# A change to a kernel

A Trainium2 kernel in raw Bass. Each change is traced through the code before it is run; then its result is given, and at the end why.

## The inputs

The reference program's inputs, by name, type and shape:

~~~text
x: float32 [1, 1024, 128]
ctx_1024: float32 [1, 6404, 128]
mask_BxSxS2_bk1: bool [1, 1024, 6404]
L0_xattn_Wq: float32 [128, 128]
L0_xattn_bq: float32 [128]
L0_xattn_Wk: float32 [128, 128]
L0_xattn_bk: float32 [128]
L0_xattn_Wv: float32 [128, 128]
L0_xattn_bv: float32 [128]
L0_xattn_Wo: float32 [128, 128]
L0_xattn_bo: float32 [128]
L0_ffn_gate_w: float32 [8, 128]
L0_ffn_w1: float32 [512, 8, 128]
L0_ffn_b1: float32 [8, 512]
L0_ffn_w2: float32 [128, 8, 512]
L0_ffn_b2: float32 [8, 128]
~~~

## The kernel

This version passes the check below. Parts that the changes do not touch are left out, as marked.

~~~python
import concourse.bass as bass
from concourse import mybir
from contextlib import ExitStack
F32 = mybir.dt.float32
BF16 = mybir.dt.bfloat16
# ... lines 6 to 11 stand in the diff
P = 128
S, D, H = 1024, 128, 16
HD = D // H
S2 = 6404
E, F = 8, 512
QT = S // P
FT = F // P
T = -(-S2 // P)
PAD = T * P - S2
KW = T * P
SCALE = float(HD) ** -0.5
BIG = 2.0 ** 100
# ... lines 24 to 29 stand in the diff
BOUND = 40.0
CTX_CUTS = [(1, 12), (12, 24), (24, 36), (36, T)]
SHIFT_ROW = 96
def build(nc, x, ctx_in, mask, Wq, bq, Wk, bk, Wv, bv, Wo, bo, gate_w, w1, b1, w2, b2, out):
    with ExitStack() as es:
        def sb(name, shape, dt):
            return es.enter_context(nc.sbuf_tensor(name, shape, dt))
        def sem(name):
# ... lines 38 to 43 stand in the diff
        arenaA = sb("arenaA", [P, 4096], F32)
        arenaB = sb("arenaB", [P, 4, 1024], F32)
        qS = sb("qS", [P, H, S], BF16)
        arenaC = sb("arenaC", [P, 1664], F32)
        wT = sb("wT", [P, 4, D], F32)
# ... lines 49 to 55 stand in the diff
        brow = sb("brow", [1, 4, D], F32)
        ones = sb("ones", [P, 512], F32)
        ident = sb("ident", [P, P], F32)
        identb = sb("identb", [P, P], BF16)
        nbig = sb("nbig", [P, P], BF16)
        maskT = sb("maskT", [P, 2, S], BF16)
        stat = sb("stat", [P, 5, QT], F32)
        keys = sb("keys", [P, 2, H, P], BF16)
        vcur = sb("vcur", [P, H, 32], F32)
        cnt4 = sb("cnt4", [P, 2, T], F32)
        tcol = sb("tcol", [64, 5], F32)
        headsel = sb("headsel", [P, H], BF16)
        bkcol = sb("bkcol", [P, 1], F32)
        norms = sb("norms", [H, 4], F32)
# ... lines 70 to 95 left out
        fold = w1T[:, :, :, :].rearrange("p e a d -> p (e a d)")[:, KW // 4:KW // 4 + T // 3 * D]
# ... lines 97 to 100 left out
        g1 = arenaC[:, 1601:1649].rearrange("p (a t) -> p a t", a=6)
# ... lines 102 to 104 left out
        kparts = arenaC[:, 1152:1344].bitcast(BF16).rearrange("p (c k) -> p c k", c=3)
        kres = arenaC[:, 640:768].rearrange("p (a k) -> p a k", a=1)
        s2row = arenaC[0:1, 768:896]
        vnext = arenaC[:, 896:1024]
        mbf = arenaC[:, 0:512].bitcast(BF16).rearrange("p (t k) -> p t k", t=QT)
        accU = arenaA[:, :].rearrange("p (g q) -> p g q", g=4)
        masks_f32 = mask_u8[:, :, :].rearrange("p t k -> p (t k)").bitcast(F32)
        w1raw = masks_f32[:, 8192:12288].rearrange("p (a e d) -> p a e d", a=4, e=E)
# ... lines 113 to 119 stand in the diff
        sq2 = after[:, 5120:6144].rearrange("p (t d) -> p t d", d=D)
        g = after[:, 5120:5888].rearrange("p (a b) -> p a b", a=12)
# ... lines 122 to 129 stand in the diff
        b6 = bank[:, 6, :]
        sizes = bank[:, 4:6, :].rearrange("p a (t h) -> p (a t) h", h=H)
        names = ("x_in w_in row_in gate_in b1_in b2_in w1_in w2_in ctx_in ctxpad pad const ln sqrt xnT_ps xT_sb "
                 "q_ps q_sb qw qr qzero wt_ps wt_sb wtb_ps wtb_sb and_ cs_ps cs_sb pl_ps pl_sb plan_ready m_cb "
# ... lines 134 to 144 stand in the diff
            sp.dma_start(x_sb[:, :, :], x.rearrange("a (p t) d -> p (a t) d", t=QT)).then_inc(s["x_in"], 16)
            for i, w in enumerate((Wq, Wk, Wv, Wo)):
                sp.dma_start(wraw[:, i, :], w).then_inc(s["w_in"], 16)
            sp.dma_start(bkcol[:, :], bk.rearrange("(n a) -> n a", a=1)).then_inc(s["row_in"], 16)
            for i, b in enumerate((bq, bk, bv, bo)):
                sp.dma_start(brow[0:1, i, :], b.rearrange("(a n) -> a n", a=1)).then_inc(s["row_in"], 16)
            c = ctx_in[0, P - PAD:S2, :].rearrange("(t p) d -> p t d", p=P)
            for k, (t0, t1) in enumerate(CTX_CUTS):
                sp.dma_start(ctx_sb[:, t0:t1, :], c[:, t0 - 1:t1 - 1, :]).then_inc(ctx_in_s[k], 16)
            m = mask.rearrange("a (p t) k -> p (a t) k", t=QT)
            for t in range(QT):
                sp.dma_start(mask_u8[:, t, PAD:KW], m[:, t, :]).then_inc(mask_in[t], 16)
            sp.wait_ge(s["q_sb"], 4)
            sp.dma_start(qparts_dram.rearrange("c p q -> p c q"), qparts[:, :, :]).then_inc(s["qw"], 16)
            sp.wait_ge(s["qw"], 16)
            sp.wait_ge(s["qzero"], 2)
# ... lines 161 to 163 left out
            def key_rows(i, chain, written, read, used, per_tile):
                sp.wait_ge(chain, i * 4 + 4)
                sp.dma_start(kparts_dram.rearrange("c p k -> p c k"), kparts[:, :, :]).then_inc(written, 16)
                sp.wait_ge(written, i * 16 + 16)
                sp.sem_inc(s["sp_at"], 1)
                sp.wait_ge(used, i * per_tile + 1)
                sp.sem_inc(s["sp_at"], 1)
# ... lines 171 to 173 left out
            sp.wait_ge(s["plan_ready"], 1)
            n = sp.value_load(plan[0:1, 64:65], min_val=1, max_val=T)
            partial = sp.value_load(plan[0:1, 66:67], min_val=0, max_val=T)
            sp.wait_ge(s["kzero"], 1)
            sp.wait_ge(s["bias"], 1)
            sp.dma_start(keys[SHIFT_ROW:SHIFT_ROW + 1, :, :, :].rearrange("p b h k -> p (b h k)").rearrange("a (p k) -> a p k", p=P), shift_fill[:, :]).then_inc(s["kshift"], 16)
            general = sp.value_load(plan[0:1, 65:66], min_val=0, max_val=1)
            with sp.If(general):
                with sp.Fori(0, n + 1) as i:
                    key_rows(i, s["m_kch"], s["m_kw"], s["m_kr"], s["m_qk"], 16)
                sp.wait_ge(s["m_kr"], n * 48 + 48)
                sp.sem_inc(s["sp_at"], 1)
                for c in range(3):
                    sp.wait_ge(s["m_finsb"], 1)
                    sp.dma_start(qS[SHIFT_ROW + c:SHIFT_ROW + 1 + c, :, :].rearrange("a h (t q) -> a (h t) q", q=P),
                                 mpT[:, c, :]).then_inc(s["shift"], 16)
            with sp.Fori(0, n + 1) as i:
                key_rows(i, s["kch"], s["kw"], s["kr"], s["qk"], 16)
            sp.wait_ge(s["mb"], partial + 1)
# ... lines 193 to 199 stand in the diff
        def _(pool):
            pool.dma_start(gate_raw[:, :], gate_w).then_inc(s["gate_in"], 16)
            pool.dma_start(b1_raw[:, :], b1).then_inc(s["b1_in"], 16)
            pool.dma_start(b2_sb[:, :], b2).then_inc(s["b2_in"], 16)
            nc.gpsimd.memset(ident[:, :], 0.0).then_inc(s["const"], 1)
            pool.wait_ge(s["const"], 1)
            nc.gpsimd.affine_select(out=ident[:, :], in_=ident[:, :], compare_op=ALU.not_equal, fill=1.0,
                                    base=0, pattern=[[-1, P]], channel_multiplier=1).then_inc(s["const"], 1)
            nc.gpsimd.memset(ones[:, :], 1.0).then_inc(s["const"], 1)
            pool.wait_ge(s["const"], 3)
            nc.gpsimd.tensor_copy(identb[:, :], ident[:, :]).then_inc(s["const"], 1)
# ... lines 211 to 213 left out
            nc.gpsimd.affine_select(out=nbig[:, :], in_=nbig[:, :], compare_op=ALU.not_equal, fill=-BIG,
                                    base=0, pattern=[[-1, P]], channel_multiplier=1).then_inc(s["const"], 1)
            nc.gpsimd.affine_select(out=tri[:, :], in_=tri[:, :], compare_op=ALU.is_gt, fill=0.0,
                                    base=0, pattern=[[1, 64]], channel_multiplier=-1).then_inc(s["const"], 1)
            nc.gpsimd.iota(iota_s[:, :], [[1, 64]], base=0, channel_multiplier=0,
                           allow_small_or_imprecise_dtypes=True).then_inc(s["const"], 1)
            nc.gpsimd.iota(iota_p[:, :], [[0, 1]], base=0, channel_multiplier=1,
                           allow_small_or_imprecise_dtypes=True).then_inc(s["const"], 1)
            nc.gpsimd.iota(iota_e[:, :], [[0, QT], [1, E]], base=0, channel_multiplier=0,
                           allow_small_or_imprecise_dtypes=True).then_inc(s["const"], 1)
# ... lines 224 to 230 left out
            nc.gpsimd.memset(keys[64:P, :, :, :].bitcast(F32), 0.0).then_inc(s["kzero"], 1)
            pool.wait_ge(s["kzero"], 1)
            nc.gpsimd.memset(vcur[:, :, :], 0.0).then_inc(s["vzero"], 1)
            pool.wait_ge(s["vzero"], 1)
# ... lines 235 to 240 left out
            nc.gpsimd.tensor_tensor(fold, cflat[:, 0:third], cflat[:, third:2 * third], ALU.add).then_inc(s["fold"], 1)
            pool.wait_ge(s["fold"], 1)
            nc.gpsimd.tensor_tensor(fold, fold, cflat[:, 2 * third:3 * third], ALU.add).then_inc(s["fold"], 1)
            w, k = T // 3, 2
            while w > 1:
                pool.wait_ge(s["fold"], k)
                if w % 2:
                    nc.gpsimd.tensor_tensor(fold[:, 0:D], fold[:, 0:D], fold[:, (w - 1) * D:w * D], ALU.add).then_inc(s["fold"], 1)
                    w, k = w - 1, k + 1
                    pool.wait_ge(s["fold"], k)
# ... lines 251 to 253 left out
                last.then_inc(s["fold"], 1)
            assert k == FOLD_STEPS
            pool.wait_ge(s["qw"], 16)
            nc.gpsimd.memset(arenaA[:, :], 0.0).then_inc(s["ac"], 1)
            pool.wait_ge(s["plan_ready"], 1)
            nc.gpsimd.memset(s2row[:, :], float(S2)).then_inc(s["s2"], 1)
            n = pool.value_load(plan[0:1, 64:65], min_val=1, max_val=T)
            def tile_in(i, cb, ct, mb, mask_used, per_tile, first):
                tile = pool.value_load(plan[0:1, bass.ds(i, 1)], min_val=0, max_val=T - 1)
                pool.wait_ge(ct, i + 1)
                nc.gpsimd.tensor_copy(cbuf[:, :], ctx_sb[:, bass.ds(tile, 1), :].rearrange("p a d -> p (a d)")).then_inc(cb, 1)
                if mb is None:
                    return
                pool.wait_ge(mask_used, i * per_tile + first)
                nc.gpsimd.tensor_copy(mbf[:, :, :], mask_u8[:, :, bass.ds(tile * P, P)]).then_inc(mb, 1)
            general = pool.value_load(plan[0:1, 65:66], min_val=0, max_val=1)
            with pool.If(general):
                with pool.Fori(0, n + 1) as i:
                    tile_in(i, s["m_cb"], s["m_ct"], s["m_mb"], s["m_qk"], 16, 17)
                pool.wait_ge(s["m_ct"], n + 2)
# ... lines 274 to 281 stand in the diff
                c[0] += 1
                ins.then_inc(done, 1)
                dve.wait_ge(done, c[0])
            mean, var, root, inv, t1 = (stat[:, k, :] for k in range(5))
            step(nc.vector.tensor_reduce(mean, xin, axis=AX.X, op=ALU.add))
            step(nc.vector.tensor_scalar(mean, mean, 1.0 / D, None, ALU.mult))
            step(nc.vector.tensor_tensor(xout, xin, mean.rearrange("p (t a) -> p t a", a=1).broadcast_to([P, QT, D]), ALU.subtract))
            step(nc.vector.tensor_tensor(scratch, xout, xout, ALU.mult))
            step(nc.vector.tensor_reduce(var, scratch, axis=AX.X, op=ALU.add))
            step(nc.vector.tensor_scalar(var, var, 1.0 / D, EPS, ALU.mult, ALU.add))
            dve.wait_ge(sqrt_done, 1)
            step(nc.vector.reciprocal(inv, root))
            step(nc.vector.tensor_tensor(t1, var, inv, ALU.mult))
# ... lines 295 to 297 left out
            nc.vector.tensor_tensor(xout, xout, inv.rearrange("p (t a) -> p t a", a=1).broadcast_to([P, QT, D]), ALU.mult).then_inc(done, 1)
        def parts3(dve, dst, src, res, chain, base):
            nc.vector.tensor_copy(dst[0], src).then_inc(chain, 1)
            dve.wait_ge(chain, base + 1)
            nc.vector.tensor_tensor(res[0], src, dst[0], ALU.subtract).then_inc(chain, 1)
            dve.wait_ge(chain, base + 2)
            nc.vector.tensor_copy(dst[1], res[0]).then_inc(chain, 1)
            dve.wait_ge(chain, base + 3)
            nc.vector.tensor_tensor(dst[2], res[0], dst[1], ALU.subtract).then_inc(chain, 1)
        @block.vector
        def _(dve):
# ... lines 309 to 317 left out
            nc.vector.tensor_reduce(headsel[:, :], identb[:, :].rearrange("p (h d) -> p h d", d=HD), axis=AX.X, op=ALU.max).then_inc(s["hs"], 1)
# ... lines 319 to 345 left out
            ob = or_acc.bitcast(U8).rearrange("p (t b) -> p t b", b=P)[:, :, 0:4]
            nc.vector.tensor_reduce(cnt4[:, 0, :], ab, axis=AX.X, op=ALU.add)
            nc.vector.tensor_reduce(cnt4[:, 1, :], ob, axis=AX.X, op=ALU.add).then_inc(s["pl_sb"], 1)
            dve.wait_ge(s["kn_ps"], CHUNKS)
            nc.vector.tensor_reduce(nmax[:, 0, :], sizes[:, T:T + QT, :].rearrange("p t h -> p h t"), axis=AX.X, op=ALU.max).then_inc(s["bd"], 1)
            nc.vector.tensor_reduce(nmax[:, 1, :], sizes[:, 0:T, :].rearrange("p t h -> p h t"), axis=AX.X, op=ALU.max).then_inc(s["bd"], 1)
            dve.wait_ge(s["pl_ps"], 1)
            nc.vector.tensor_scalar(tcol[0:T, 0:1], b6[0:T, 0:1], 255.0 * 4 * P - 0.5, None, ALU.is_lt)
            nc.vector.tensor_scalar(tcol[0:T, 1:2], b6[0:T, 1:2], 0.5, None, ALU.is_lt).then_inc(s["pl_sb"], 1)
            dve.wait_ge(s["pl_sb"], 2)
            nc.vector.tensor_tensor(tcol[0:T, 2:3], tcol[0:T, 0:1], tcol[0:T, 1:2], ALU.subtract).then_inc(s["pl_sb"], 1)
            dve.wait_ge(s["bd_ps"], 1)
            nc.vector.tensor_reduce(norms[:, 0:2], bank[0:H, 2, 0:2 * P].rearrange("p (a k) -> p a k", a=2), axis=AX.X, op=ALU.max).then_inc(s["bd"], 1)
            dve.wait_ge(s["bd"], 3)
            nc.vector.tensor_tensor(norms[:, 2:3], norms[:, 0:1], norms[:, 1:2], ALU.mult).then_inc(s["bd"], 1)
            dve.wait_ge(s["pl_ps"], 2)
            nc.vector.tensor_tensor(tcol[0:T, 3:4], b6[0:T, 4:5], tcol[0:T, 1:2], ALU.mult).then_inc(s["pl_sb"], 1)
            dve.wait_ge(s["pl_sb"], 4)
            nc.vector.scalar_tensor_tensor(tcol[0:T, 4:5], b6[0:T, 3:4], tcol[0:T, 2:3], tcol[0:T, 3:4], ALU.mult, ALU.add).then_inc(s["pl_sb"], 1)
            dve.wait_ge(s["pl_sb"], 5)
            nc.vector.tensor_scalar(hot[0:T, :], iota_s[0:T, :], tcol[0:T, 4:5], tcol[0:T, 0:1], ALU.is_equal, ALU.mult).then_inc(s["pl_sb"], 1)
            dve.wait_ge(s["bd_ps"], 2)
            nc.vector.tensor_reduce(bound[:, 0:1], bank[0:1, 4, 0:H], axis=AX.X, op=ALU.max).then_inc(s["bd"], 1)
# ... lines 369 to 372 left out
            dve.wait_ge(s["bd_sqrt"], 1)
            nc.vector.tensor_scalar(bound[:, 2:3], bound[:, 1:2], BOUND / SCALE, None, ALU.is_le).then_inc(s["bd"], 1)
            dve.wait_ge(s["bd"], 6)
            nc.vector.tensor_scalar(plan[0:1, 65:66], bound[:, 2:3], -1.0, 1.0, ALU.mult, ALU.add).then_inc(s["bd"], 1)
# ... lines 377 to 379 left out
            nc.vector.tensor_copy(shift_fill[:, :], bank[:, 4, 64:65].broadcast_to([P, 2 * H])).then_inc(s["bias"], 1)
# ... lines 381 to 388 left out
            with dve.If(general):
# ... lines 390 to 395 left out
                with dve.Fori(0, n) as i:
                    for u in range(16):
# ... lines 398 to 401 left out
                        nc.vector.tensor_reduce(tmax[:, 8 * hh:8 * hh + 8, t], bank[:, 2 * hh:2 * hh + 2, :].rearrange("p a (h k) -> p (a h) k", k=P),
                                                axis=AX.X, op=ALU.max).then_inc(s["m_red"], 1)
# ... lines 404 to 430 left out
            def mask_copy(i):
                dve.wait_ge(s["mt"], i + 2)
                nc.vector.tensor_copy(maskT[:, bass.ds(i % 2, 1), :], maskT_ps.rearrange("p (a q) -> p a q", a=1)).then_inc(s["mc"], 1)
            def value_copy():
                nc.vector.tensor_copy(vcur[:, :, 0:HD], vnext[:, :].rearrange("p (h d) -> p h d", d=HD)).then_inc(s["vc"], 1)
            def add(i, k):
                dve.wait_ge(s["pv"], i * 8 + k + 5)
                dve.wait_ge(s["ac"], i * 8 + k + 2)
                a = accU[:, k // 2, 512 * (k % 2):512 * (k % 2) + 512]
                nc.vector.tensor_tensor(a, bank[:, 4 + k % 2, :], a, ALU.add).then_inc(s["ac"], 1)
            dve.sem_inc(s["ac"], 1)
# ... lines 442 to 471 left out
            dve.wait_ge(s["ac"], n * 8 + 2)
            dve.sem_inc(s["dve_at"], 1)
# ... lines 474 to 479 left out
            for hf in range(2):
                dve.wait_ge(s["u_ps"], hf + 1)
# ... lines 482 to 491 left out
                nc.vector.scalar_tensor_tensor(weight, flag, float(S2), U[:, :, HD], ALU.mult, ALU.add).then_inc(s["u_dve"], 1)
# ... lines 493 to 500 left out
                nc.vector.tensor_tensor(cq, cq, over(inv), ALU.mult).then_inc(s["u_dve"], 1)
# ... lines 502 to 505 left out
            nc.vector.tensor_tensor(x2, x_sb[:, :, :], bank[:, 2:4, :].rearrange("p a (t d) -> p (a t) d", d=D), ALU.add).then_inc(s["x2s"], 1)
            dve.wait_ge(s["x2s"], 1)
            layer_norm(dve, x2, xn2, sq2, s["ln2"], s["sqrt2"])
            for k in range(2):
                dve.wait_ge(s["x2T_ps"], k + 1)
                nc.vector.tensor_copy(x2T[:, 512 * k:512 * k + 512], bank[:, k, :]).then_inc(s["x2T_sb"], 1)
            c = [0]
            def step(ins):
                c[0] += 1
                ins.then_inc(s["gt"], 1)
                dve.wait_ge(s["gt"], c[0])
            dve.wait_ge(s["lg"], 1)
            ge = [g[:, k, :].rearrange("p (t e) -> p t e", e=E) for k in range(12)]
            ie = iota_e[:, :].rearrange("p (t e) -> p t e", e=E)
            b8 = lambda a: a.rearrange("p (t a) -> p t a", a=1).broadcast_to([P, QT, E])
            lg = bank[:, 2, 0:QT * E].rearrange("p (t e) -> p t e", e=E)
            step(nc.vector.tensor_reduce(g1[:, 0, :], lg, axis=AX.X, op=ALU.max))
            step(nc.vector.tensor_tensor(ge[0], lg, b8(g1[:, 0, :]), ALU.subtract))
            dve.wait_ge(s["gtexp"], 1)
            step(nc.vector.tensor_reduce(g1[:, 1, :], ge[1], axis=AX.X, op=ALU.add))
            step(nc.vector.reciprocal(g1[:, 2, :], g1[:, 1, :]))
# ... lines 527 to 554 stand in the diff
            nc.scalar.activation(stat[:, 2, :], stat[:, 1, :], ACT.Sqrt).then_inc(s["sqrt"], 1)
            act.wait_ge(s["wt_ps"], 1)
# ... lines 557 to 563 stand in the diff
            nc.scalar.activation(bk_turned[:, :].rearrange("p (d h) -> p h d", h=H), brow[0:1, 1, :].rearrange("p (h d) -> p h d", d=HD), ACT.Copy).then_inc(s["wk_sb"], 1)
            act.wait_ge(s["q_sb"], 2)
            act.wait_ge(s["row_in"], 80)
            for k in range(2):
                nc.scalar.activation(squares[:, k, :], bank[:, 2 + k, :], ACT.Square).then_inc(s["sqr"], 1)
            for c in range(CHUNKS + 1):
                if c < CHUNKS:
                    w = min(512, KW - 512 * c)
                    act.wait_ge(s["cc_ps"], c + 1)
                    nc.scalar.activation(ctx_cT[:, c % 2, 0:w], bank[:, c % 2, 0:w], ACT.Copy).then_inc(s["cc_sb"], 1)
                if c >= 1:
                    w = min(512, KW - 512 * (c - 1))
                    act.wait_ge(s["kk_ps"], c)
                    if c < 3:
                        act.wait_ge(s["qn_ps"], 1)
                    else:
                        act.wait_ge(s["kn_ps"], c - 2)
                    nc.scalar.activation(squares[:, (c - 1) % 2, 0:w], bank[:, 6 + (c - 1) % 2, 0:w], ACT.Square, bias=bkcol[:, :]).then_inc(s["sqr"], 1)
            act.wait_ge(s["bd"], 5)
            nc.scalar.activation(bound[:, 1:2], bound[:, 0:1], ACT.Sqrt, scale=1.02).then_inc(s["bd_sqrt"], 1)
            act.wait_ge(s["plan_ready"], 1)
            n = act.value_load(plan[0:1, 64:65], min_val=1, max_val=T)
            act.sem_inc(s["ex"], 2)
            with act.Fori(0, n) as i:
                for u in range(16):
                    act.wait_ge(s["qk"], i * 16 + u + 18)
# ... lines 590 to 612 stand in the diff
            pe.wait_ge(s["const"], 11)
            pe.wait_ge(s["w_in"], 64)
            for i in range(4):
                last = nc.tensor.transpose(bank[:, 4, i * P:(i + 1) * P], wraw[:, i, :], ident[:, :])
            last.then_inc(s["wt_ps"], 1)
            pe.wait_ge(s["ln"], 12)
            for t in range(QT):
                last = nc.tensor.transpose(bank[:, t // 4, (t % 4) * P:(t % 4 + 1) * P], xn[:, t, :], ident[:, :])
                if t % 4 == 3:
                    last.then_inc(s["xnT_ps"], 1)
            pe.wait_ge(s["wt_sb"], 1)
# ... lines 624 to 635 left out
            pe.wait_ge(s["wt_sb"], 3)
            pe.wait_ge(s["hs"], 1)
            for k in range(2):
                pe.wait_ge(s["sqr"], k + 1)
                for t in range(4):
                    last = mm(sizes[:, T + 4 * k + t, :], squares[:, k, t * P:(t + 1) * P], headsel[:, :], start=True, stop=True)
            last.then_inc(s["qn_ps"], 1)
# ... lines 643 to 645 left out
            for c in range(CHUNKS + 2):
                if c < CHUNKS:
                    tiles = range(4 * c, min(4 * c + 4, T))
                    if c >= 2:
                        pe.wait_ge(s["cc_sb"], c - 1)
# ... lines 651 to 654 left out
                    last.then_inc(s["cc_ps"], 1)
                if 1 <= c <= CHUNKS:
                    w = min(512, KW - 512 * (c - 1))
                    pe.wait_ge(s["cc_sb"], c)
                    if c >= 3:
                        pe.wait_ge(s["sqr"], c)
                    mm(bank[:, 6 + (c - 1) % 2, 0:w], wT[:, 1, :], ctx_cT[:, (c - 1) % 2, 0:w], start=True, stop=True).then_inc(s["kk_ps"], 1)
                if c >= 2:
                    w = min(512, KW - 512 * (c - 2))
                    pe.wait_ge(s["sqr"], c + 1)
                    for t in range(w // P):
                        last = mm(sizes[:, 4 * (c - 2) + t, :], squares[:, (c - 2) % 2, t * P:(t + 1) * P], headsel[:, :], start=True, stop=True)
                    last.then_inc(s["kn_ps"], 1)
            pe.wait_ge(s["sqr"], CHUNKS + 2)
            pe.wait_ge(s["pl_sb"], 1)
            mm(b6[0:T, 0:1], cnt4[:, 0, :], ones[:, 0:1], start=True, stop=True)
            mm(b6[0:T, 1:2], cnt4[:, 1, :], ones[:, 0:1], start=True, stop=True).then_inc(s["pl_ps"], 1)
            pe.wait_ge(s["bd"], 2)
            nc.tensor.transpose(bank[0:H, 2, 0:P], nmax[:, 0, :], ident[:, :])
            nc.tensor.transpose(bank[0:H, 2, P:2 * P], nmax[:, 1, :], ident[:, :]).then_inc(s["bd_ps"], 1)
# ... lines 675 to 677 left out
            mm(b6[0:T, 4:5], ones[0:T, 0:T], tcol[0:T, 2:3], start=False, stop=True).then_inc(s["pl_ps"], 1)
            pe.wait_ge(s["bd"], 4)
            mm(bank[0:1, 4, 0:H], norms[:, 2:3], ident[0:H, 0:H], start=True, stop=True).then_inc(s["bd_ps"], 1)
# ... lines 681 to 683 left out
            mm(b6[0:1, 129:130], tcol[0:T, 2:3], ones[0:T, 0:1], start=True, stop=True).then_inc(s["pl_ps"], 1)
            pe.wait_ge(s["plan_ready"], 1)
            mm(bank[:, 4, 64:65], ones[0:1, 0:P], bound[0:1, 3:4], start=True, stop=True).then_inc(s["bd_row"], 1)
            pe.wait_ge(s["pl_sb"], 7)
            n = pe.value_load(plan[0:1, 64:65], min_val=1, max_val=T)
            def turn(i, cb, ct):
                pe.wait_ge(cb, i + 1)
                nc.tensor.transpose(b6[:, 0:P], cbuf[:, :], ident[:, :]).then_inc(ct, 1)
# ... lines 692 to 699 left out
            pe.wait_ge(s["wk_sb"], 2)
# ... lines 701 to 703 left out
            with pe.If(general):
                pe.sem_inc(s["m_ct"], 1)
                pe.sem_inc(s["m_qk"], 16)
# ... lines 707 to 733 left out
                pe.wait_ge(s["kones"], 1)
                pe.sem_inc(s["pe_at"], 1)
            pe.sem_inc(s["ct"], 1)
            pe.sem_inc(s["pv"], 4)
            pe.sem_inc(s["qk"], 16)
            pe.sem_inc(s["qk"], 1)
            pe.sem_inc(s["mt"], 1)
# ... lines 741 to 750 left out
            def values(i, k, half):
                if half == 0:
                    pe.wait_ge(s["ex"], i * 16 + 2 * k + 4)
                    pe.wait_ge(s["ac"], i * 8 + k + 1)
# ... lines 755 to 801 left out
            def sums_turn(half):
# ... lines 803 to 805 left out
                last.then_inc(s["u_ps"], 1)
            pe.wait_ge(s["ac"], n * 8 + 2)
            pe.wait_ge(s["vc"], n + 1)
            sums_turn(0)
            pe.wait_ge(s["fold"], FOLD_STEPS)
            pe.wait_ge(s["s2"], 1)
            mm(b6[:, 200:201], csum[:, :], ones[:, 0:1], start=True, stop=True).then_inc(s["cs_ps"], 1)
            pe.wait_ge(s["cs_sb"], 1)
            mm(b6[0:1, 256:384], csT[:, :], wT[:, 2, :], start=True, stop=True).then_inc(s["cs_ps"], 1)
            pe.wait_ge(s["cs_sb"], 2)
            mm(b6[:, 384:512], ones[0:1, 0:P], vsrow[0:1, :], start=True, stop=False)
            mm(b6[:, 384:512], s2row[0:1, :], brow[0:1, 2, :], start=False, stop=True).then_inc(s["cs_ps"], 1)
            pe.wait_ge(s["cs_sb"], 3)
            sums_turn(1)
# ... lines 820 to 846 stand in the diff
                if t % 4 == 3:
                    last.then_inc(s["x2T_ps"], 1)
            pe.wait_ge(s["x2T_sb"], 2)
# ... lines 850 to 874 stand in the diff
                if t % 4 == 3:
                    last.then_inc(s["gT_ps"], 1)
            pe.wait_ge(s["gT_sb"], 2)
# ... lines 878 to 887 stand in the diff
    import numpy as _np
    import concourse.bacc as _bacc
    from concourse import mybir as _mybir
    from concourse.bass_utils import run_bass_kernel_spmd as _run
    nc = _bacc.Bacc("TRN2", target_bir_lowering=False, num_devices=1)
    arrays, args = {}, []
    for name in _INS:
        a = _np.ascontiguousarray(inputs[name])
        arrays[f"in_{name}_dram"] = a
        args.append(nc.dram_tensor(f"in_{name}_dram", a.shape, _mybir.dt.from_np(a.dtype), kind="ExternalInput").ap())
    args.append(nc.dram_tensor("out_0_dram", (1, S, D), F32, kind="ExternalOutput").ap())
# ... lines 899 to 901 left out
~~~

## The check

Each version is built for the chip and then run in the instruction-level simulator with its race detector on. The run must end, and the outputs must be finite and agree with the reference within bounds. A version can fail by a data race, a semaphore race, a deadlock, NaN or inf, wrong values, a read of memory that it has not written, or a refusal by the build. The simulator fills memory that was never written with NaN and refuses most reads of bytes that still belong to an earlier tile.

## Change 1, to the kernel above

~~~diff
--- before.py
+++ after.py
@@ -6,6 +6,7 @@
 U8 = mybir.dt.uint8
 U16 = mybir.dt.uint16
 I32 = mybir.dt.int32
+U32 = mybir.dt.uint32
 ACT = mybir.ActivationFunctionType
 ALU = mybir.AluOpType
 AX = mybir.AxisListType
@@ -24,6 +25,11 @@
 EPS = 1e-5
 FOLD_STEPS = 7
 GATE_STEPS = 18
+PAIRS = 2 * S
+NT = (PAIRS - E) // P + E
+ROW = D + 2
+XS_CUTS = [(0, 2), (2, 8), (8, 16), (16, NT)]
+WST = 1032
 NC = 9
 CHUNKS = -(-T // 4)
 BF16_ONES = 1.0 + 0x3F80 / 2.0 ** 23
@@ -38,6 +44,8 @@
             return es.enter_context(nc.semaphore(name))
         kparts_dram = nc.dram_tensor("kparts_dram", (3, P, P), BF16, kind="Internal").ap()
         qparts_dram = nc.dram_tensor("qparts_dram", (3, P, S), BF16, kind="Internal").ap()
+        xs_dram = nc.dram_tensor("xs_dram", (NT * P, ROW), F32, kind="Internal").ap()
+        ys_dram = nc.dram_tensor("ys_dram", (PAIRS + 3 * P, D), F32, kind="Internal").ap()
         mask_u8 = sb("mask_u8", [P, QT, KW], U8)
         ctx_sb = sb("ctx_sb", [P, T, D], F32)
         x_sb = sb("x_sb", [P, QT, D], F32)
@@ -49,7 +57,7 @@
         wk_turned = sb("wk_turned", [P, D], F32)
         bk_turned = sb("bk_turned", [1, D], F32)
         gateT = sb("gateT", [P, E], F32)
-        b1T = sb("b1T", [P, FT, E], F32)
+        b1T = sb("b1T", [P, E, FT], F32)
         b2_sb = sb("b2_sb", [E, D], F32)
         w1T = sb("w1T", [P, E, FT, P], F32)
         w2T = sb("w2T", [P, E, FT, D], F32)
@@ -113,7 +121,9 @@
         w2raw = masks_f32[:, 4096:8192].rearrange("p (e f) -> p e f", e=E)
         after = ctx_sb[:, :, :].rearrange("p t d -> p (t d)")
         x2 = after[:, 0:1024].rearrange("p (t d) -> p t d", d=D)
-        xn2 = after[:, 1024:2048].rearrange("p (t d) -> p t d", d=D)
+        rows = [arenaA[:, ROW * QT * k:ROW * QT * (k + 1)].rearrange("p (t c) -> p t c", c=ROW) for k in range(2)]
+        xn2 = rows[0][:, :, 0:D]
+        back = [arenaA[:, 2080:3104], after[:, 4096:5120]]
         x2T = after[:, 2048:3072]
         ctxq = after[:, 3072:4096].rearrange("p (t d) -> p t d", d=D)
         ctxqT = after[:, 4096:5120]
@@ -122,8 +132,30 @@
         epi_e = after[0:E, 3072:4096]
         nmax = early[:, 2688:2720].rearrange("p (a h) -> p a h", a=2)
         squares = early[:, 2176:2688].bitcast(BF16).rearrange("p (b k) -> p b k", b=2)
-        hT = masks_f32[:, 0:8192].rearrange(
-            "p (b t q) -> p b t q", b=2, t=FT)
+        xs_sb = masks_f32[:, 0:NT * ROW].rearrange("p (j c) -> p j c", c=ROW)
+        hT = masks_f32[:, 3000:4024].rearrange("p (b t q) -> p b t q", b=2, t=FT)
+        tail = arenaB[:, :, :].rearrange("p a b -> p (a b)")
+        before_b = tail[:, 0:64].bitcast(BF16)
+        ones_b = tail[:, 64:128].bitcast(BF16)
+        steps_j = tail[:, 128:192].rearrange("p (e j) -> p e j", j=QT)
+        below = tail[:, 192:256].rearrange("p (e f) -> p e f", f=E)
+        wst = tail[:, 256:256 + 3 * WST].rearrange("p (b c) -> p b c", b=3)
+        xsT = tail[:, 3352:3608].rearrange("p (b q) -> p b q", b=2)
+        ysb = tail[:, 3608:3992].rearrange("p (b d) -> p b d", b=3)
+        fill = w1T[:, :, :, :].rearrange("p e a d -> p (e a d)")[:, 0:3 * ROW].rearrange("p (b c) -> p b c", b=3)
+        tile_idx = after[0:1, 1024:1216].rearrange("p (j e) -> p j e", e=E)
+        tile_cmp = after[0:1, 1216:1408].rearrange("p (j e) -> p j e", e=E)
+        tile_e = after[0:1, 1408:1432]
+        tile_e_i = after[0:1, 1432:1456].bitcast(I32)
+        cmp_j = after[:, 1456:1520].rearrange("p (e j) -> p e j", j=QT)
+        n_tiles = after[:, 1520:1528]
+        tiles_below = after[:, 1528:1536]
+        tiles_upto = after[:, 1536:1544]
+        place = after[:, 1544:1608]
+        placed = after[:, 1608:1736].rearrange("p (k q) -> p k q", k=2)
+        slots = after[:, 1736:1752].bitcast(I32)
+        slots_f = after[:, 1784:1800]
+        oh_b = after[:, 1752:1784].bitcast(BF16)
         maskw = mask_u8[:, :, :].bitcast(I32)
         bank = es.enter_context(nc.psum_tensor("bank", [P, 8, 512], F32))
         maskT_ps = bank[:, 7, :].bitcast(BF16)
@@ -134,11 +166,13 @@
                  "m_ct m_ctsb m_kv m_kch m_kw m_kr m_mb m_qk m_red m_max m_fin m_finT m_finsb shift cb ct ctsb kv "
                  "kch kw kr vc mb mt mc vn fold or_ qk ex pv ac u_ps u_dve cq_ps cq_sb at_ps x2s ln2 sqrt2 x2T_ps "
                  "x2T_sb lg gt gtexp gT_ps gT_sb hps hact yps yacc b2ps outs vinit sp_at pool_at dve_at pe_at hs "
-                 "qn_ps kn_ps bd bd_ps bd_sqrt bd_row kones sqr cc_ps cc_sb kk_ps wk_sb s2 bias kzero vzero "
+                 "qn_ps kn_ps bd bd_ps bd_sqrt bd_row kones sqr cc_ps cc_sb kk_ps wk_sb xs_fill fill rows scat T_ps T_sb stg rank_ps slot tile_tab acc0 acc1 fin tconst s2 bias kzero vzero "
                  "kshift").split()
         s = {n: sem(n) for n in names}
         ctx_in_s = [sem(f"ctx_in{k}") for k in range(len(CTX_CUTS))]
         mask_in = [sem(f"mask_in{t}") for t in range(QT)]
+        xs_in = [sem(f"xs_in{k}") for k in range(len(XS_CUTS))]
+        y_out = [sem(f"y_out{k}") for k in range(3)]
         block = es.enter_context(nc.Block())
         @block.sync
         def _(sp):
@@ -193,7 +227,18 @@
             sp.sem_inc(s["sp_at"], 1)
             sp.dma_start(w1raw, w1.rearrange("(a p) e d -> p a e d", p=P)).then_inc(s["w1_in"], 16)
             sp.dma_start(w2raw, w2).then_inc(s["w2_in"], 16)
-            sp.wait_ge(s["yacc"], E * QT + 1)
+            sp.wait_ge(s["fill"], 2)
+            for b in range(3):
+                sp.dma_start(xs_dram.rearrange("(j s) c -> s j c", s=P)[:, b:NT:3, :],
+                             fill[:, b:b + 1, :].broadcast_to([P, len(range(b, NT, 3)), ROW])).then_inc(s["xs_fill"], 16)
+            sp.wait_ge(s["scat"], 16 * 2 * QT)
+            for k, (j0, j1) in enumerate(XS_CUTS):
+                sp.dma_start(xs_sb[:, j0:j1, :], xs_dram.rearrange("(j s) c -> s j c", s=P)[:, j0:j1, :]).then_inc(xs_in[k], 16)
+            for b in range(3):
+                sp.wait_ge(y_out[b], 16 * len(range(b, NT, 3)))
+            sp.dma_start(back[0].rearrange("p (t d) -> p t d", d=D), ys_dram[0:S, :].rearrange("(p t) d -> p t d", t=QT)).then_inc(s["acc0"], 16)
+            sp.dma_start(back[1].rearrange("p (t d) -> p t d", d=D), ys_dram[S:2 * S, :].rearrange("(p t) d -> p t d", t=QT)).then_inc(s["acc1"], 16)
+            sp.wait_ge(s["fin"], 2)
             sp.dma_start(out.rearrange("a (p t) d -> p (a t) d", t=QT), x2).then_inc(s["outs"], 16)
             sp.wait_ge(s["outs"], 16)
         @block.gpsimd
@@ -274,8 +319,43 @@
                 pool.sem_inc(s["pool_at"], 1)
                 pool.wait_ge(s["m_mb"], n + 1)
                 pool.sem_inc(s["pool_at"], 1)
+            nc.gpsimd.memset(fill[:, :, :], 0.0).then_inc(s["fill"], 1)
+            pool.wait_ge(s["fill"], 1)
+            nc.gpsimd.iota(fill[:, :, ROW - 1].bitcast(I32), [[P, 3]], base=PAIRS, channel_multiplier=1).then_inc(s["fill"], 1)
             with pool.Fori(0, n + 1) as i:
                 tile_in(i, s["cb"], s["ct"], None, None, 0, 0)
+            pool.wait_ge(s["u_ps"], 2)
+            nc.gpsimd.memset(before_b[:, :], 1.0).then_inc(s["tconst"], 1)
+            nc.gpsimd.memset(ones_b[:, :], 1.0).then_inc(s["tconst"], 1)
+            nc.gpsimd.memset(below[:, :, :], 1.0).then_inc(s["tconst"], 1)
+            pool.wait_ge(s["tconst"], 3)
+            nc.gpsimd.affine_select(out=before_b[:, :], in_=before_b[:, :], compare_op=ALU.is_gt, fill=0.0,
+                                    base=0, pattern=[[1, P]], channel_multiplier=-1).then_inc(s["tconst"], 1)
+            nc.gpsimd.affine_select(out=below[:, :, :], in_=below[:, :, :], compare_op=ALU.is_gt, fill=0.0,
+                                    base=0, pattern=[[1, E], [-1, E]], channel_multiplier=0).then_inc(s["tconst"], 1)
+            nc.gpsimd.iota(steps_j[:, :, :], [[0, E], [P, QT]], base=0, channel_multiplier=0,
+                           allow_small_or_imprecise_dtypes=True).then_inc(s["tconst"], 1)
+            pool.wait_ge(s["ac"], n * 8 + 2)
+            pool.wait_ge(s["fold"], FOLD_STEPS)
+            pool.sem_inc(s["pool_at"], 1)
+            nc.gpsimd.iota(tile_idx[:, :, :], [[1, 24], [0, E]], base=0, channel_multiplier=0,
+                           allow_small_or_imprecise_dtypes=True).then_inc(s["tconst"], 1)
+            for k in range(2):
+                nc.gpsimd.iota(rows[k][:, :, ROW - 1].bitcast(I32), [[1, QT]], base=k * S, channel_multiplier=QT).then_inc(s["rows"], 1)
+            pool.wait_ge(s["ln2"], 12)
+            nc.gpsimd.tensor_copy(rows[1][:, :, 0:D], xn2).then_inc(s["rows"], 1)
+            pool.wait_ge(s["rows"], 3)
+            pool.wait_ge(s["xs_fill"], 48)
+            pool.wait_ge(s["slot"], 8)
+            for k in range(2):
+                for t in range(QT):
+                    c = k * QT + t
+                    nc.gpsimd.indirect_dma_start(xs_dram, bass.IndirectOffsetOnAxis(ap=slots[:, c:c + 1].bitcast(U32), axis=0),
+                                                 rows[k][:, t, :], None).then_inc(s["scat"], 16)
+            for j in range(NT):
+                pool.wait_ge(s["yacc"], j + 2)
+                nc.gpsimd.indirect_dma_start(ys_dram, bass.IndirectOffsetOnAxis(ap=xs_sb[:, j, ROW - 1:ROW].bitcast(U32), axis=0),
+                                             ysb[:, j % 3, :], None).then_inc(y_out[j % 3], 16)
         def layer_norm(dve, xin, xout, scratch, done, sqrt_done):
             c = [0]
             def step(ins):
@@ -527,28 +607,77 @@
             step(nc.vector.tensor_tensor(ge[2], ge[1], b8(g1[:, 2, :]), ALU.mult))
             cur = ge[2]
             for k in range(2):
-                step(nc.vector.tensor_reduce(g1[:, 3, :], cur, axis=AX.X, op=ALU.max))
-                step(nc.vector.tensor_tensor(ge[3], cur, b8(g1[:, 3, :]), ALU.is_lt))
+                step(nc.vector.tensor_reduce(rows[k][:, :, D], cur, axis=AX.X, op=ALU.max))
+                step(nc.vector.tensor_tensor(ge[3], cur, rows[k][:, :, D:D + 1].broadcast_to([P, QT, E]), ALU.is_lt))
                 step(nc.vector.scalar_tensor_tensor(ge[4], ge[3], 64.0, ie, ALU.mult, ALU.add))
                 step(nc.vector.tensor_reduce(g1[:, 4, :], ge[4], axis=AX.X, op=ALU.min))
                 step(nc.vector.tensor_tensor(ge[5 + k], ie, b8(g1[:, 4, :]), ALU.is_equal))
                 if k == 0:
                     step(nc.vector.scalar_tensor_tensor(ge[7], ge[5], -2.0, ge[2], ALU.mult, ALU.add))
                     cur = ge[7]
-            step(nc.vector.tensor_tensor(ge[8], ge[5], ge[6], ALU.add))
-            step(nc.vector.tensor_tensor(ge[9], ge[8], ge[2], ALU.mult))
+            ob = oh_b.rearrange("p (t e) -> p t e", e=E)
+            step(nc.vector.tensor_tensor(ob, ge[5], ge[6], ALU.add))
+            step(nc.vector.tensor_tensor(ge[9], ob, ge[2], ALU.mult))
             assert c[0] == GATE_STEPS
+            def slot_step(ins, k):
+                ins.then_inc(s["slot"], 1)
+                dve.wait_ge(s["slot"], k)
+            dve.wait_ge(s["rank_ps"], 2)
+            dve.wait_ge(s["tconst"], 7)
+            slot_step(nc.vector.tensor_tensor(cmp_j, bank[:, 0, 0:E].rearrange("p (e a) -> p e a", a=1).broadcast_to([P, E, QT]), steps_j, ALU.is_gt), 1)
+            slot_step(nc.vector.tensor_reduce(n_tiles, cmp_j, axis=AX.X, op=ALU.add), 2)
+            slot_step(nc.vector.tensor_tensor(cmp_j, n_tiles.rearrange("p (a e) -> p a e", a=1).broadcast_to([P, E, E]), below, ALU.mult), 3)
+            slot_step(nc.vector.tensor_reduce(tiles_below, cmp_j, axis=AX.X, op=ALU.add), 4)
+            slot_step(nc.vector.scalar_tensor_tensor(place.rearrange("p (t e) -> p t e", e=E), tiles_below.rearrange("p (a e) -> p a e", a=1).broadcast_to([P, QT, E]), float(P),
+                                                     bank[:, 3, 0:QT * E].rearrange("p (t e) -> p t e", e=E), ALU.mult, ALU.add), 5)
+            slot_step(nc.vector.tensor_tensor(placed, g[:, 5:7, :], place.rearrange("p (a q) -> p a q", a=1).broadcast_to([P, 2, QT * E]), ALU.mult), 6)
+            slot_step(nc.vector.tensor_reduce(slots_f, placed.rearrange("p k (t e) -> p (k t) e", e=E), axis=AX.X, op=ALU.add), 7)
+            slot_step(nc.vector.tensor_copy(slots, slots_f), 8)
+            nc.vector.tensor_tensor(tiles_upto[0:1, :], tiles_below[0:1, :], n_tiles[0:1, :], ALU.add).then_inc(s["tile_tab"], 1)
+            dve.wait_ge(s["tile_tab"], 1)
+            nc.vector.tensor_tensor(tile_cmp, tiles_upto[0:1, :].rearrange("p (a e) -> p a e", a=1).broadcast_to([1, 24, E]), tile_idx, ALU.is_le).then_inc(s["tile_tab"], 1)
+            dve.wait_ge(s["tile_tab"], 2)
+            nc.vector.tensor_reduce(tile_e, tile_cmp, axis=AX.X, op=ALU.add).then_inc(s["tile_tab"], 1)
+            dve.wait_ge(s["tile_tab"], 3)
+            nc.vector.tensor_scalar(tile_e_i, tile_e, float(E - 1), None, ALU.min).then_inc(s["tile_tab"], 1)
             for k in range(2):
                 dve.wait_ge(s["gT_ps"], k + 1)
                 nc.vector.tensor_copy(epi_e[:, 512 * k:512 * k + 512], bank[0:E, k, :]).then_inc(s["gT_sb"], 1)
             dve.wait_ge(s["b2ps"], 1)
             nc.vector.tensor_tensor(x2, x2, bank[:, 2:4, :].rearrange("p a (t d) -> p (a t) d", d=D), ALU.add).then_inc(s["yacc"], 1)
-            for e in range(E):
-                for t in range(QT):
-                    dve.wait_ge(s["yps"], e * QT + t + 1)
-                    dve.wait_ge(s["yacc"], max(1, (e - 1) * QT + t + 2))
-                    last = nc.vector.scalar_tensor_tensor(x2[:, t, :], bank[:, 6 + t % 2, 0:P], ge[9][:, t, e:e + 1], x2[:, t, :],
-                                                          ALU.mult, ALU.add).then_inc(s["yacc"], 1)
+            dve.wait_ge(s["tile_tab"], 4)
+            dve.wait_ge(s["wtb_sb"], 16)
+            def slot_rows(j):
+                dve.wait_ge(s["T_ps"], j + 1)
+                if j >= 2:
+                    dve.wait_ge(s["hps"], j - 1)
+                nc.vector.tensor_copy(xsT[:, j % 2, :], bank[:, j % 2, 0:P]).then_inc(s["T_sb"], 1)
+            def stage(j):
+                e = dve.value_load(tile_e_i[0:1, j:j + 1], min_val=0, max_val=E - 1)
+                if j >= 3:
+                    dve.wait_ge(s["yps"], j - 2)
+                nc.vector.tensor_copy(wst[:, j % 3, 0:512], w1T[:, bass.ds(e, 1), :, :].rearrange("p x a f -> p (x a f)"))
+                nc.vector.tensor_copy(wst[:, j % 3, 1024:1024 + FT], b1T[:, bass.ds(e, 1), :].rearrange("p x a -> p (x a)"))
+                nc.vector.tensor_copy(wst[:, j % 3, 512:1024], w2T[:, bass.ds(e, 1), :, :].rearrange("p x a d -> p (x a d)")).then_inc(s["stg"], 1)
+            def gated(j):
+                dve.wait_ge(s["yps"], j + 1)
+                if j >= 3:
+                    dve.wait_ge(y_out[j % 3], 16 * (j // 3))
+                nc.vector.tensor_scalar(ysb[:, j % 3, :], bank[:, 4 + j % 2, 0:P], xs_sb[:, j, D:D + 1], None, ALU.mult).then_inc(s["yacc"], 1)
+            stage(0)
+            stage(1)
+            slot_rows(0)
+            slot_rows(1)
+            for j in range(NT):
+                if j + 2 < NT:
+                    stage(j + 2)
+                    slot_rows(j + 2)
+                gated(j)
+            for k in range(2):
+                dve.wait_ge(s["acc0" if k == 0 else "acc1"], 16)
+                if k == 1:
+                    dve.wait_ge(s["fin"], 1)
+                nc.vector.tensor_tensor(x2, x2, back[k].rearrange("p (t d) -> p t d", d=D), ALU.add).then_inc(s["fin"], 1)
         @block.scalar
         def _(act):
             act.wait_ge(s["ln"], 6)
@@ -557,7 +686,7 @@
             nc.scalar.activation(wT[:, :, :], bank[:, 4, :].rearrange("p (a b) -> p a b", a=4), ACT.Copy).then_inc(s["wt_sb"], 1)
             act.wait_ge(s["wt_ps"], 2)
             nc.scalar.activation(gateT[:, :], bank[:, 5, 0:E], ACT.Copy).then_inc(s["wt_sb"], 1)
-            nc.scalar.activation(b1T[:, :, :], bank[:, 5, 64:64 + FT * E].rearrange("p (a e) -> p a e", a=FT), ACT.Copy).then_inc(s["wt_sb"], 1)
+            nc.scalar.activation(b1T[:, :, :].rearrange("p e a -> p a e"), bank[:, 5, 64:64 + FT * E].rearrange("p (a e) -> p a e", a=FT), ACT.Copy).then_inc(s["wt_sb"], 1)
             act.wait_ge(s["wt_sb"], 1)
             nc.scalar.activation(wk_turned[:, :].rearrange("p (d h) -> p h d", h=H), wT[:, 1, :].rearrange("p (h d) -> p h d", d=HD), ACT.Copy).then_inc(s["wk_sb"], 1)
             act.wait_ge(s["row_in"], 80)
@@ -590,23 +719,23 @@
                     act.wait_ge(s["pv"], i * 8 + u // 2 + 1)
                     nc.scalar.activation(probs[u % 8], bank[:, 2 * (u % 2):2 * (u % 2) + 2, :].rearrange("p a b -> p (a b)"),
                                          ACT.Exp, scale=SCALE).then_inc(s["ex"], 1)
+            act.wait_ge(s["ln2"], 6)
+            nc.scalar.activation(stat[:, 2, :], stat[:, 1, :], ACT.Sqrt).then_inc(s["sqrt2"], 1)
+            act.wait_ge(s["gt"], 2)
+            nc.scalar.activation(g[:, 1, :], g[:, 0, :], ACT.Exp).then_inc(s["gtexp"], 1)
+            act.wait_ge(s["xs_fill"], 48)
             for k in range(16):
                 act.wait_ge(s["wtb_ps"], k + 1)
                 dst = w1T[:, k % 8, :, :] if k < 8 else w2T[:, k - 8, :, :]
-                nc.scalar.activation(dst, bank[:, (2 if k < 8 else 6) + k % 2, :].rearrange("p (a b) -> p a b", a=FT), ACT.Copy).then_inc(s["wtb_sb"], 1)
-                if k == 12:
-                    act.wait_ge(s["ln2"], 6)
-                    nc.scalar.activation(stat[:, 2, :], stat[:, 1, :], ACT.Sqrt).then_inc(s["sqrt2"], 1)
-            act.wait_ge(s["gt"], 2)
-            nc.scalar.activation(g[:, 1, :], g[:, 0, :], ACT.Exp).then_inc(s["gtexp"], 1)
-            for e in range(E):
-                for k in range(2 * FT):
-                    c = e * 2 * FT + k
-                    act.wait_ge(s["hps"], c + 1)
-                    if e >= 2 and k == 0:
-                        act.wait_ge(s["yps"], (e - 1) * QT)
-                    nc.scalar.activation(hT[:, e % 2, k // 2, 512 * (k % 2):512 * (k % 2) + 512], bank[:, 4 + c % 2, :],
-                                         ACT.Gelu_apprx_tanh, bias=b1T[:, k // 2, e:e + 1]).then_inc(s["hact"], 1)
+                nc.scalar.activation(dst, bank[:, 4 + k % 4, :].rearrange("p (a b) -> p a b", a=FT), ACT.Copy).then_inc(s["wtb_sb"], 1)
+            for j in range(NT):
+                act.wait_ge(s["hps"], j + 1)
+                if j >= 2:
+                    act.wait_ge(s["yps"], j - 1)
+                for a in range(FT):
+                    last = nc.scalar.activation(hT[:, j % 2, a, :], bank[:, 2 + j % 2, a * P:(a + 1) * P],
+                                                ACT.Gelu_apprx_tanh, bias=wst[:, j % 3, 1024 + a:1025 + a])
+                last.then_inc(s["hact"], 1)
         @block.tensor
         def _(pe):
             mm = nc.tensor.matmul
@@ -820,27 +949,23 @@
             def expert_weights(k0, k1):
                 pe.wait_ge(s["w1_in" if k0 < E else "w2_in"], 16)
                 for k in range(k0, k1):
-                    if k >= 2:
-                        pe.wait_ge(s["wtb_sb"], k - 1)
+                    if k >= 4:
+                        pe.wait_ge(s["wtb_sb"], k - 3)
                     for a in range(FT):
                         src = w1raw[:, a, k, :] if k < E else w2raw[:, k - E, a * P:(a + 1) * P]
-                        last = nc.tensor.transpose(bank[:, (2 if k < E else 6) + k % 2, a * P:(a + 1) * P], src, ident[:, :])
+                        last = nc.tensor.transpose(bank[:, 4 + k % 4, a * P:(a + 1) * P], src, ident[:, :])
                     last.then_inc(s["wtb_ps"], 1)
             for hf in range(2):
                 pe.wait_ge(s["u_dve"], 5 * hf + 5)
                 for t in range(4 * hf, 4 * hf + 4):
                     last = nc.tensor.transpose(bank[:, t // 4, (t % 4) * P:(t % 4 + 1) * P], ctxq[:, t, :], ident[:, :])
                 last.then_inc(s["cq_ps"], 1)
-                if hf == 0:
-                    expert_weights(0, E)
-            pe.wait_ge(s["wtb_sb"], E)
             for t in range(QT):
                 pe.wait_ge(s["cq_sb"], t // 4 + 1)
                 o = bank[:, 2 + t // 4, (t % 4) * P:(t % 4 + 1) * P]
                 mm(o, ctxqT[:, t * P:(t + 1) * P], wT[:, 3, :], start=True, stop=False)
                 last = mm(o, ones[0:1, 0:P], brow[0:1, 3, :], start=False, stop=True)
             last.then_inc(s["at_ps"], 1)
-            expert_weights(E, 2 * E)
             pe.wait_ge(s["ln2"], 12)
             for t in range(QT):
                 last = nc.tensor.transpose(bank[:, t // 4, (t % 4) * P:(t % 4 + 1) * P], xn2[:, t, :], ident[:, :])
@@ -850,25 +975,18 @@
             for t in range(QT):
                 last = mm(bank[:, 2, t * E:(t + 1) * E], x2T[:, t * P:(t + 1) * P], gateT[:, :], start=True, stop=True)
             last.then_inc(s["lg"], 1)
-            def up(e):
-                for k in range(2 * FT):
-                    c = e * 2 * FT + k
-                    if c >= 2:
-                        pe.wait_ge(s["hact"], c - 1)
-                    mm(bank[:, 4 + c % 2, :], w1T[:, e, k // 2, :], x2T[:, 512 * (k % 2):512 * (k % 2) + 512],
-                       start=True, stop=True).then_inc(s["hps"], 1)
-            def down(e):
-                pe.wait_ge(s["hact"], (e + 1) * 2 * FT)
-                for t in range(QT):
-                    c = e * QT + t
-                    if c >= 2:
-                        pe.wait_ge(s["yacc"], c)
-                    for a in range(FT):
-                        last = mm(bank[:, 6 + t % 2, 0:P], hT[:, e % 2, a, t * P:(t + 1) * P], w2T[:, e, a, :],
-                                  start=(a == 0), stop=(a == FT - 1))
-                    last.then_inc(s["yps"], 1)
-            up(0)
+            pe.wait_ge(s["gt"], GATE_STEPS - 1)
+            pe.wait_ge(s["tconst"], 7)
+            mm(bank[:, 3, 0:QT * E], before_b[:, :], oh_b[:, :], start=True, stop=False)
+            for t in range(1, QT):
+                last = mm(bank[:, 3, t * E:QT * E], ones_b[:, :], oh_b[:, 0:(QT - t) * E], start=False, stop=(t == QT - 1))
+            last.then_inc(s["rank_ps"], 1)
+            for t in range(QT):
+                last = mm(bank[:, 0, 0:E], ones_b[:, :], oh_b[:, t * E:(t + 1) * E], start=(t == 0), stop=(t == QT - 1))
+            last.then_inc(s["rank_ps"], 1)
+            expert_weights(0, E)
             pe.wait_ge(s["gt"], GATE_STEPS)
+            pe.wait_ge(s["slot"], 8)
             pe.wait_ge(s["b2_in"], 16)
             for t in range(QT):
                 last = nc.tensor.transpose(bank[0:E, t // 4, (t % 4) * P:(t % 4 + 1) * P], g[:, 9, t * E:(t + 1) * E], ident[:, :])
@@ -878,10 +996,41 @@
             for t in range(QT):
                 last = mm(bank[:, 2 + t // 4, (t % 4) * P:(t % 4 + 1) * P], epi_e[:, t * P:(t + 1) * P], b2_sb[:, :], start=True, stop=True)
             last.then_inc(s["b2ps"], 1)
-            for e in range(E):
-                if e + 1 < E:
-                    up(e + 1)
-                down(e)
+            expert_weights(E, 2 * E)
+            pe.wait_ge(s["yacc"], 1)
+            pe.wait_ge(s["wtb_sb"], 2 * E)
+            first = {j0: k for k, (j0, _) in enumerate(XS_CUTS)}
+            def slots_turn(j):
+                if j in first:
+                    pe.wait_ge(xs_in[first[j]], 16)
+                if j >= 2:
+                    pe.wait_ge(s["T_sb"], j - 1)
+                nc.tensor.transpose(bank[:, j % 2, 0:P], xs_sb[:, j, 0:D], ident[:, :]).then_inc(s["T_ps"], 1)
+            def up(j):
+                pe.wait_ge(s["T_sb"], j + 1)
+                pe.wait_ge(s["stg"], j + 1)
+                if j >= 2:
+                    pe.wait_ge(s["hact"], j - 1)
+                for a in range(FT):
+                    last = mm(bank[:, 2 + j % 2, a * P:(a + 1) * P], wst[:, j % 3, a * P:(a + 1) * P], xsT[:, j % 2, :], start=True, stop=True)
+                last.then_inc(s["hps"], 1)
+            def down(j):
+                pe.wait_ge(s["hact"], j + 1)
+                if j >= 2:
+                    pe.wait_ge(s["yacc"], j)
+                for a in range(FT):
+                    last = mm(bank[:, 4 + j % 2, 0:P], hT[:, j % 2, a, :], wst[:, j % 3, 512 + a * P:512 + (a + 1) * P],
+                              start=(a == 0), stop=(a == FT - 1))
+                last.then_inc(s["yps"], 1)
+            slots_turn(0)
+            slots_turn(1)
+            up(0)
+            for j in range(NT):
+                if j + 1 < NT:
+                    up(j + 1)
+                if j + 2 < NT:
+                    slots_turn(j + 2)
+                down(j)
 _INS = ['x', 'ctx_1024', 'mask_BxSxS2_bk1', 'L0_xattn_Wq', 'L0_xattn_bq', 'L0_xattn_Wk', 'L0_xattn_bk', 'L0_xattn_Wv',
         'L0_xattn_bv', 'L0_xattn_Wo', 'L0_xattn_bo', 'L0_ffn_gate_w', 'L0_ffn_w1', 'L0_ffn_b1', 'L0_ffn_w2', 'L0_ffn_b2']
 def kernel(**inputs):
~~~

### Trace

1. The hunks, in the diff's order.
- Constants: `U32`; `PAIRS`=2048, `NT`=2040//128+8=23, `ROW`=130, `XS_CUTS`, `WST`=1032.
- DRAM scratch: `xs_dram` [2944,130], `ys_dram` [2432,128].
- `b1T` becomes [P,E,FT]; its ScalarE copy is rearranged to match.
- Views: `rows`, `xn2`, `back[0]` in `arenaA`; `xs_sb`, `hT` in `masks_f32`; constants, `wst`, `xsT`, `ysb` in `arenaB`; `fill` in `w1T`; small tables in `after[1024:1800]`.
- New semaphores, with `xs_in[4]` and `y_out[3]`.
- SP: fills `xs_dram`, loads `xs_sb` and `back`, stores on `fin`.
- Pool: `fill`, constants, iotas, 16 scatters on `scat`, 23 on `y_out`.
- DVE: gate into `rows[k][:, :, D]`, slot arithmetic, `stage`, `slot_rows`, `gated`, final adds.
- ACT: Sqrt and Exp first, weight copies from banks 4 to 7, Gelu per tile.
- PE: rank matmuls into banks 3 and 0, `expert_weights` moved, new tile loop.

2. Do the views overlap? `rows` ends at 2080, where `back[0]` starts. `xs_sb` ends at 23·130=2990, `hT` covers 3000:4024, `w2raw` starts at 4096. In `tail`, `wst` ends at 256+3096=3352, `xsT` at 3608, `ysb` at 3992. `cmp_j` is 8×8, as QT=E=8. `fill` covers `w1T[0:390]`; `fold` starts at KW//4=1632. `tile_idx` holds 24×8=192 values. All ranges are disjoint.

3. Is `fill` written or overwritten too early? The memset has no wait of its own. The offset KW//4 of `fold` hints at an early view of `w1T[0:1632]` (`or_acc` perhaps); those definitions are left out. Pool has passed `plan_ready` by then, which follows the reductions over `ob`. Later, `act.wait_ge(s["xs_fill"], 48)` precedes the copy into `w1T`. `fill` counts memset 1, iota 2, and SP waits for 2.

4. The fill DMAs. `b:NT:3` gives 8, 8 and 7 tiles on disjoint rows, 3×16=48. The source repeats by a zero step in dim 1, which the Trainium skill, "DMA: Bandwidth & Descriptors", allows for a source. Pad indices are 2048+128b+p, at most 2431, inside 2432 rows and unique within each scatter.

5. Pool writes into reused arenas. `tail` is written after `u_ps`≥2; what `arenaB` held (`probs`, presumably) is left out, and `u_ps` follows `ac`≥8n+2 on PE. The iota into `rows[k][:, :, 129]` lands in `arenaA`, which is `accU`. `sums_turn(1)` ends in `then_inc(s["u_ps"])`, so Pool's wait for 2 covers PE's reads of `accU`. `tile_idx` lands in `ctx_sb`: fold reads are waited by `FOLD_STEPS`; the `tile_in` copies precede `cb`, `ct` and `u_ps`. `tconst` counts 3+1+1+1+1=7, and only 3 and 7 are waited, both full counts at their point. `rows` reaches 3 likewise.

6. Scatters into `xs_dram`. They read `xn2` (`ln2`≥12), column D and `slots`. Column D is written in gate steps that DVE itself waits on before `slot` reaches 8, so `pool.wait_ge(s["slot"], 8)` orders it. The fill is ordered by `xs_fill`≥48. SP waits for all 256 of `scat`. Sixteen scatters are in flight on one tensor; their rows are distinct if the slots are.

7. Slot values. Bank 3: `before_b` counts earlier partitions for (t,e); trip t=1 adds totals of tile t'−1 to columns 8:64, and t=7 adds tile 0 to columns 56:64. The rank counts all earlier tiles plus earlier partitions, so it is unique per expert. One `start=True` opens the bank, and later matmuls add on columns already written. Bank 0 holds counts c_e; `cmp_j` tests c_e>128j for j=0..7, giving ceil(c_e/128), with c_e≤1024. `below` keeps e−f>0. The tiles total at most (2048+8·127)/128, under 24, so 23. `tile_e` counts experts with `tiles_upto`≤j, capped at 7. `oh_b` holds 0 or 1, exact in bf16. The second gate value is the maximum of `ge[7]`, where only the first choice was lowered, so it is the raw probability as in `ge[9]`.

8. Banks before the loop. Rank matmuls follow `gt`≥17, after DVE read banks 2, 3, 0, 1 and `lg`. `expert_weights(0, E)` needs `wtb_sb` up to 4; ACT reaches these after Exp and `xs_fill`, with no cycle. Earlier readers of banks 4 to 7 precede `u_dve` and `cs_sb`, which PE has waited on. The gate transposes into bank 0 and the b2 matmuls into banks 2:4 follow `slot`≥8. At k=8 the wait is `wtb_sb`≥5, covering k=4 on bank 4. Loop entry waits `yacc`≥1 and `wtb_sb`≥16; bank 0 was released by `gT_sb`≥2.

9. Can the loop deadlock? PE order: turn0, turn1, up0, then up(j+1), turn(j+2), down(j). DVE order: stage0, stage1, rows0, rows1, then stage(j+2), rows(j+2), gated(j).
- j=0: up1 needs `T_sb`≥2, `stg`≥2, both from the prologue. turn2 needs `T_sb`≥1. rows2 needs `T_ps`≥3, `hps`≥1. down0 needs `hact`≥1. gated0 makes `yacc` 2.
- j=1: up2 needs `T_sb`≥3, `stg`≥3, `hact`≥1. stage3 needs `yps`≥1. ACT tile 2 waits `yps`≥1.
- j=10: down10 waits `yacc`≥10, which is gated8, the last reader of bank 4. stage12 waits `yps`≥10, down9, the last user of slot 0.
- j=22: gated22 waits `yps`≥23 and `y_out[1]`≥112, the seven scatters 1..19. SP then waits 128, 128, 112.
Every wait points backwards. Scatter j is issued after `yacc`≥j+2, which follows `y_out`≥16(j//3), so one DMA is in flight per semaphore. Pad rows for slot b are rewritten only after that wait.

10. Does `stg` cover all three copies? In `stage`, the copies into `wst[:, j%3, 0:512]` and `wst[:, j%3, 1024:1028]` carry no increment; only the third has `then_inc(s["stg"], 1)`. PE's `up(j)` reads 0:512 after `stg`≥j+1 and `T_sb`≥j+1, both later DVE instructions. The Trainium skill, "PSUM — Partial Sum Buffer", calls the VectorE queue strict FIFO and says an attached increment fires on that instruction's completion. The Trainium skill, "VectorE: DVE Perf Modes", warns that consecutive DVE instructions are not a visibility fence, but says one intervening DVE instruction removes the stale read. The first copy has two behind it; the bias copy has one, plus `slot_rows(j)` before `hps`≥j+1 releases ACT. That closes it on those statements.

11. Remaining reuse. ACT's bias read of slot j%3 precedes `hact`, then down(j), then `yps`≥j+1 in stage(j+3). `b1T` was written early by ACT, ordered through `wtb_sb`≥16. `xs_sb` loads overwrite old mask bytes after `scat`; `gated` and Pool read `xs_sb` after `T_ps`, which follows `xs_in`. `back[1]` overwrites `ctxqT`, read before `at_ps`. Rows 0:2048 of `ys_dram` each get one write, index k·1024+8p+t, matching `(p t)`. The first final add rereads `x2`, last written at `yacc` 1; DVE's wait on `yps`≥1 follows PE's `yacc`≥1. `wtb_sb`≥E, removed, guarded banks 2, 3 only for the old placement.

12. Registers: 23 unrolled `value_load` calls on DVE feed `bass.ds`; on the limit, the Trainium skill does not say.

13. Weighing. No printed line yields a certain fault: counts match, banks are released by waits, and the slots are unique. The open risks are the left-out early tenants of `w1T` and `arenaB`, the concurrent scatters on one DRAM tensor, and builder acceptance of the indirect DMAs and register loads. The riskiest new access is PE's read of `wst[:, j%3, 0:512]`, closed by `pe.wait_ge(s["stg"], j + 1)`. The forecast is a pass, with a data race next and a build refusal after it.

Verdict before the run: it passes the check (chance of passing: 58 in 100).

### Result

The version passed the check. It also gave the right result on a Trainium2 chip.

## Why change 1 passed

A near version failed with a data race:

~~~text
RaceCondition: Single-core race (core 0)
WRITE(ys_dram) without proper synchronization with prior op WRITE(ys_dram) that updates y_out2 to 64, but this WRITE only waited on y_out2 >= 48. Both are SDMA packets (numbered per (queue, engine) ring, over the whole run, in the order their producers registered them): prior is packet #31 on SWDGE queue 0 (qPoolDynamic) engine 8; current is packet #32 on SWDGE queue 0 (qPoolDynamic) engine 8: same ring (engine 8), but no packet from #31 up to (not including) #32 carries DMB or WB, and a bit on the later packet itself orders nothing before it. Remedy: DMB or WB on the earlier packet (or one be [cut]
[cut]
~~~

From that version to this one (the hunks that bear on the fault; 2 others are left out):

~~~diff
--- before.py
+++ after.py
@@ -46,5 +46,5 @@
         qparts_dram = nc.dram_tensor("qparts_dram", (3, P, S), BF16, kind="Internal").ap()
         xs_dram = nc.dram_tensor("xs_dram", (NT * P, ROW), F32, kind="Internal").ap()
-        ys_dram = nc.dram_tensor("ys_dram", (PAIRS + P, D), F32, kind="Internal").ap()
+        ys_dram = nc.dram_tensor("ys_dram", (PAIRS + 3 * P, D), F32, kind="Internal").ap()
         mask_u8 = sb("mask_u8", [P, QT, KW], U8)
         ctx_sb = sb("ctx_sb", [P, T, D], F32)
@@ -143,5 +143,5 @@
         xsT = tail[:, 3352:3608].rearrange("p (b q) -> p b q", b=2)
         ysb = tail[:, 3608:3992].rearrange("p (b d) -> p b d", b=3)
-        fill = w1T[:, :, :, :].rearrange("p e a d -> p (e a d)")[:, 0:ROW]
+        fill = w1T[:, :, :, :].rearrange("p e a d -> p (e a d)")[:, 0:3 * ROW].rearrange("p (b c) -> p b c", b=3)
         tile_idx = after[0:1, 1024:1216].rearrange("p (j e) -> p j e", e=E)
         tile_cmp = after[0:1, 1216:1408].rearrange("p (j e) -> p j e", e=E)
@@ -229,6 +229,7 @@
             sp.dma_start(w2raw, w2).then_inc(s["w2_in"], 16)
             sp.wait_ge(s["fill"], 2)
-            sp.dma_start(xs_dram.rearrange("(j s) c -> s j c", s=P),
-                         fill.rearrange("p (a c) -> p a c", a=1).broadcast_to([P, NT, ROW])).then_inc(s["xs_fill"], 16)
+            for b in range(3):
+                sp.dma_start(xs_dram.rearrange("(j s) c -> s j c", s=P)[:, b:NT:3, :],
+                             fill[:, b:b + 1, :].broadcast_to([P, len(range(b, NT, 3)), ROW])).then_inc(s["xs_fill"], 16)
             sp.wait_ge(s["scat"], 16 * 2 * QT)
             for k, (j0, j1) in enumerate(XS_CUTS):
@@ -319,7 +320,7 @@
                 pool.wait_ge(s["m_mb"], n + 1)
                 pool.sem_inc(s["pool_at"], 1)
-            nc.gpsimd.memset(fill[:, :], 0.0).then_inc(s["fill"], 1)
+            nc.gpsimd.memset(fill[:, :, :], 0.0).then_inc(s["fill"], 1)
             pool.wait_ge(s["fill"], 1)
-            nc.gpsimd.iota(fill[:, ROW - 1:ROW].bitcast(I32), [[0, 1]], base=PAIRS, channel_multiplier=1).then_inc(s["fill"], 1)
+            nc.gpsimd.iota(fill[:, :, ROW - 1].bitcast(I32), [[P, 3]], base=PAIRS, channel_multiplier=1).then_inc(s["fill"], 1)
             with pool.Fori(0, n + 1) as i:
                 tile_in(i, s["cb"], s["ct"], None, None, 0, 0)
~~~

The weak place is the padding of `ys_dram`. Unused slots keep the index from `fill`, so every scatter that holds padding also writes pad rows. The code orders a scatter only behind scatters three or more tiles back: `dve.wait_ge(y_out[j % 3], 16 * (j // 3))` in `gated`, passed on by `pool.wait_ge(s["yacc"], j + 2)`.

Here the iota `[[P, 3]], base=PAIRS` and the fill over `b:NT:3` give tile j the rows 2048+128·(j%3)+p, at most 2431 in `PAIRS + 3 * P` rows. Only tiles a multiple of three apart share pad rows, and that wait orders them.

The near version had one block, `[[0, 1]], base=PAIRS`, for all tiles. The write that takes `y_out2` to 64 is the fourth with j%3=2, so j=11. The later write, likely j=12, had seen only the 48 that `gated(11)` waits for.

The rule: two DMAs that write the same bytes are not ordered by sharing a ring. The message states it for packets #31 and #32, where the earlier carries no DMB or WB; this version gets the order from a wait on the earlier DMA's completion semaphore. The `back` loads read only rows 0:2048, so that race would likely not alter the output on a chip (not run).

The trace in hindsight. Step 9 decided it, with step 4's pad indices: "Pad rows for slot b are rewritten only after that wait." Step 13 named PE's read of `wst` as riskiest; the near version's failure points to the pad rows of `ys_dram`.

Steps 3, 5 and 8 rested on left-out lines (early tenants of `w1T`, `arenaB` and banks 4 to 7, the body of `sums_turn`). Step 10 applied a statement about a same-engine read to readers on PE and ACT. Step 12 stayed open.

The pass settles, for this run, those tenants, the 16 concurrent scatters and the build's acceptance of the 23 `value_load` calls. The chip run gave the right result.

To carry over. When indirect scatters send unused slots to dummy rows, list which scatters share those rows and check that each such pair is ordered, as here by a wait on the earlier DMA's completion semaphore. With a rotating set of semaphores, where a scatter waits only for the earlier scatters on its own semaphore, each semaphore needs its own block of dummy rows.
